# Filler matmuls on the tensor engine during the weight prologue and the first group

A Trainium2 kernel in raw Bass, reviewed for correctness before it was run.

## The reference

~~~python
import numpy as np
import jax
import jax.numpy as jnp
def _softmax(x, axis=-1):
    return jax.nn.softmax(x, axis=axis)
def _gelu(x):
    return jax.nn.gelu(x, approximate=True)
def _silu(x):
    return jax.nn.silu(x)
def _sigmoid(x):
    return jax.nn.sigmoid(x)
def _layernorm(x, axis=-1, eps=1e-05):
    m = jnp.mean(x, axis=axis, keepdims=True)
    v = jnp.var(x, axis=axis, keepdims=True)
    return (x - m) / jnp.sqrt(v + eps)
def _scatter_add(tgt, idx, src, axis=0):
    return tgt.at[idx].add(src)
def _segment_sum(src, seg, n):
    return jax.ops.segment_sum(src, seg, n)
kernel_name = 'mk_vit_tower_d1_tok_img768_r4_b78b77'
def setup_inputs(seed: int=0):
    np.random.seed(seed)
    _w = jnp.asarray
    def _rec_inputs():
        import jax
        import jax.numpy as jnp
        _rk = jax.random.key(seed)
        x = -0.000147625 + 0.999875 * jax.random.normal(jax.random.fold_in(_rk, 1), (64, 12, 224, 224), jnp.float32)
        return x
    x = _rec_inputs()
    def _L0_tok_setup():
        import jax, jax.numpy as jnp
        import numpy as np
        IMG = 224
        PATCH = 16
        EMBED = 192
        C = 12
        B = 64
        key = jax.random.key(seed)
        k1, k2 = jax.random.split(key)
        x = jax.random.normal(k1, (B, C, IMG, IMG), dtype=jnp.float32)
        channel_weights = jax.random.normal(k2, (C, EMBED), dtype=jnp.float32)
        return {'x': x, 'channel_weights': channel_weights}
    _L0_tok_all = _L0_tok_setup()
    _L0_tok_in = {k: v for k, v in _L0_tok_all.items() if k in ('channel_weights',)}
    del _L0_tok_all
    def _L0_attn_setup():
        import jax, jax.numpy as jnp
        import numpy as np
        import math
        D_MODEL = 192
        N_HEADS = 12
        B, L = (2, 512)
        ALPHA = 0.3
        key = jax.random.key(seed)
        ks = jax.random.split(key, 7)
        s = 0.02
        return {'x': jax.random.normal(ks[0], (B, L, D_MODEL), dtype=jnp.float32), 'Wqkv_w': jax.random.normal(ks[1], (D_MODEL, 3 * D_MODEL), dtype=jnp.float32) * s, 'Wqkv_b': jax.random.normal(ks[2], (3 * D_MODEL,), dtype=jnp.float32) * s, 'sel_w': jax.random.normal(ks[3], (D_MODEL, 2), dtype=jnp.float32) * s, 'sel_b': jax.random.normal(ks[4], (2,), dtype=jnp.float32) * s, 'out_w': jax.random.normal(ks[5], (D_MODEL, D_MODEL), dtype=jnp.float32) * s, 'out_b': jax.random.normal(ks[6], (D_MODEL,), dtype=jnp.float32) * s, 'temperature': jnp.ones((1,), dtype=jnp.float32) * (math.sqrt(D_MODEL) * ALPHA)}
    _L0_attn_all = _L0_attn_setup()
    _L0_attn_in = {k: v for k, v in _L0_attn_all.items() if k in ('Wqkv_w', 'Wqkv_b', 'sel_w', 'sel_b', 'out_w', 'out_b', 'temperature')}
    del _L0_attn_all
    def _L0_ffn_setup():
        import jax, jax.numpy as jnp
        import numpy as np
        B, S, D_IN, D_HID, D_OUT = (32, 128, 192, 768, 192)
        key = jax.random.key(seed)
        k1, k2, k3, k4 = jax.random.split(key, 4)
        init_k = float(np.sqrt(1.0 / D_IN))
        init_k2 = float(np.sqrt(1.0 / D_HID))
        x = jax.random.normal(k1, (B, S, D_IN), dtype=jnp.float32)
        in_weight = jax.random.uniform(k2, (D_HID, D_IN), dtype=jnp.float32, minval=-init_k, maxval=init_k)
        in_bias = jax.random.uniform(k3, (D_HID,), dtype=jnp.float32, minval=-init_k, maxval=init_k)
        out_weight = jax.random.uniform(k4, (D_HID, D_OUT), dtype=jnp.float32, minval=-init_k2, maxval=init_k2)
        return {'x': x, 'in_weight': in_weight, 'in_bias': in_bias, 'out_weight': out_weight}
    _L0_ffn_all = _L0_ffn_setup()
    _L0_ffn_in = {k: v for k, v in _L0_ffn_all.items() if k in ('in_weight', 'in_bias', 'out_weight')}
    del _L0_ffn_all
    return {'x': x, 'L0_tok_channel_weights': _L0_tok_in['channel_weights'], 'L0_attn_Wqkv_w': _L0_attn_in['Wqkv_w'], 'L0_attn_Wqkv_b': _L0_attn_in['Wqkv_b'], 'L0_attn_sel_w': _L0_attn_in['sel_w'], 'L0_attn_sel_b': _L0_attn_in['sel_b'], 'L0_attn_out_w': _L0_attn_in['out_w'], 'L0_attn_out_b': _L0_attn_in['out_b'], 'L0_attn_temperature': _L0_attn_in['temperature'], 'L0_ffn_in_weight': _L0_ffn_in['in_weight'], 'L0_ffn_in_bias': _L0_ffn_in['in_bias'], 'L0_ffn_out_weight': _L0_ffn_in['out_weight']}
def reference(x, L0_tok_channel_weights, L0_attn_Wqkv_w, L0_attn_Wqkv_b, L0_attn_sel_w, L0_attn_sel_b, L0_attn_out_w, L0_attn_out_b, L0_attn_temperature, L0_ffn_in_weight, L0_ffn_in_bias, L0_ffn_out_weight):
    import jax
    import jax.numpy as jnp
    def _L0_tok_ref(x, channel_weights):
        import jax, jax.numpy as jnp
        import numpy as np
        IMG = 224
        PATCH = 16
        EMBED = 192
        C = 12
        B = 64
        Bb, Cc, H, W = x.shape
        K = PATCH
        n = H // K
        pooled = x.reshape(Bb, Cc, n, K, n, K).sum(axis=(3, 5))
        out = jnp.einsum('bcij,ce->bije', pooled, channel_weights)
        return out.reshape(Bb, n * n, EMBED)
    def _L0_attn_ref(x, Wqkv_w, Wqkv_b, sel_w, sel_b, out_w, out_b, temperature):
        import jax, jax.numpy as jnp
        import numpy as np
        import math
        D_MODEL = 192
        N_HEADS = 12
        B, L = (2, 512)
        ALPHA = 0.3
        b, l, d = x.shape
        h = N_HEADS
        hd = d // h
        qkv = (x @ Wqkv_w + Wqkv_b).reshape(b, l, 3, h, hd)
        q, k_, v = (qkv[:, :, 0], qkv[:, :, 1], qkv[:, :, 2])
        scale = 1.0 / math.sqrt(hd)
        scores = jnp.einsum('bthd,bshd->bhts', q, k_ * scale)
        causal_mask = jnp.triu(jnp.full((l, l), -10000.0, dtype=scores.dtype), 1)
        attn = jax.nn.softmax(scores + causal_mask, axis=-1)
        ctx = jnp.einsum('bhts,bshd->bthd', attn, v).reshape(b, l, d)
        attn_output = ctx @ out_w + out_b
        selection = jax.nn.softmax((x @ sel_w + sel_b) / temperature, axis=-1)[..., 1:]
        k_sel = int(math.ceil(math.sqrt(l)))
        _, idx = jax.lax.top_k(selection[..., 0], k_sel)
        gated = attn_output * selection
        src = jnp.take_along_axis(gated, idx[..., None], axis=1)
        y = jax.vmap(lambda xb, ib, sb: xb.at[ib].add(sb))(x, idx, src)
        return y
    def _L0_ffn_ref(x, in_weight, in_bias, out_weight):
        import jax, jax.numpy as jnp
        import numpy as np
        B, S, D_IN, D_HID, D_OUT = (32, 128, 192, 768, 192)
        lead = x.shape[:-1]
        xt = x.reshape(-1, in_weight.shape[1])
        h = jax.nn.gelu(jnp.einsum('td,hd->th', xt, in_weight) + in_bias, approximate=False)
        out = jnp.einsum('th,ho->to', h, out_weight)
        return out.reshape(*lead, out_weight.shape[1])
    h = _L0_tok_ref(x, L0_tok_channel_weights)
    h = h + _L0_attn_ref(_layernorm(h, axis=-1), L0_attn_Wqkv_w, L0_attn_Wqkv_b, L0_attn_sel_w, L0_attn_sel_b, L0_attn_out_w, L0_attn_out_b, L0_attn_temperature)
    h = h + _L0_ffn_ref(_layernorm(h, axis=-1), L0_ffn_in_weight, L0_ffn_in_bias, L0_ffn_out_weight)
    return h
_drawn_inputs = setup_inputs
def setup_inputs(seed=0):
    import zlib
    import numpy as np
    out = dict(_drawn_inputs(seed))
    spreads = {}
    factors = {'L0_attn_Wqkv_w': 35.547,
     'L0_attn_Wqkv_b': 64.0,
     'L0_attn_sel_w': 34.818,
     'L0_attn_sel_b': 64.0,
     'L0_attn_out_w': 34.98,
     'L0_attn_out_b': 64.0,
     'L0_ffn_in_weight': 8.0,
     'L0_ffn_in_bias': 23.657,
     'L0_ffn_out_weight': 8.0}
    for name, (base, spread) in spreads.items():
        noise = np.random.default_rng([zlib.crc32(name.encode()), seed]).standard_normal(out[name].shape)
        drawn = base * np.exp(spread * noise) if base else spread * noise
        out[name] = jnp.asarray(drawn.astype(out[name].dtype))
    for name, factor in factors.items():
        out[name] = (out[name] * factor).astype(out[name].dtype)
    return out
~~~

## The kernel before

This version passed the check below.

Parts that the change does not touch are left out, as marked.

~~~python
import numpy as np
import concourse.bass as bass
from concourse import mybir
from contextlib import ExitStack
B, C, IMG, PATCH, D, HEADS, HID = 64, 12, 224, 16, 192, 12, 768
N = IMG // PATCH
T = N * N
HD = D // HEADS
KSEL = int(np.ceil(np.sqrt(T)))
GB = 4
NG = B // GB
BC = GB * C
SLOTS = GB * KSEL
HALF = T // 2
GT = GB * T
Z1 = BC
ZR = 64
PR = ZR
FR = PR + BC
AUX = 3
PF = BC + 1
TMC = 2 * BC + GB * AUX
FC = PR + TMC
W1 = C + 1
PAIRS = 8
WPART_OF = [0, 1, 2, 0, 1, 2, 0, 1]
SK = PAIRS * W1
DH = D // 2
HP = HEADS // 2
ROWS = 2 * SLOTS
ODD = 64
KM = ZR + SLOTS
PROWS = ODD + SLOTS
HT = HID // 128
HA = 4
FT = 7
FP = T // FT
OT = GB * FP
QR = 4
QB = QR * IMG
NQ = GB * C * IMG // QR // 128
TQ = 3
XT = NQ // TQ
NT = NG * XT
ADDED = (3,)
HALVED = (0, 5)
EARLY = (0,)
END = NG + 5
MM = HT + 1
NF1 = 2 * HT
EPS = 1e-5
NEG = -10000.0
COLS = {}
# ... lines 54 to 59 left out
NCOLS = _at
# ... lines 61 to 93 left out
def program(nc, x, cw, wqkv, bqkv, selw, selb, ow, ob, temp, w1t, b1, w2, consts, e48, e13r, out):
    f32, bf16, i32 = mybir.dt.float32, mybir.dt.bfloat16, mybir.dt.int32
    ALU, ACT, AX = mybir.AluOpType, mybir.ActivationFunctionType, mybir.AxisListType
# ... lines 97 to 99 left out
    scratch = nc.dram_tensor("patch_sums", (NG, 128, NQ * N), f32, kind="Internal").ap()
    sums_in = scratch.rearrange("g p q -> g (p q)").rearrange("g (r q) -> g r q", r=BC)
    with ExitStack() as ctx:
        def sb(name, shape, dt=f32):
            return ctx.enter_context(nc.sbuf_tensor(name, shape, dt))
        def ps(name):
            return ctx.enter_context(nc.psum_tensor(name, [128, 512], f32))
        def sem(name):
            return ctx.enter_context(nc.semaphore(name))
        K = sb("K", [128, NCOLS])
# ... lines 110 to 119 left out
        OB = sb("OB", [ZR, D])
# ... lines 121 to 123 left out
        TMR = sb("TMR", [PF, TMC])
# ... lines 125 to 128 left out
        X = [sb(f"X{k}", [128, TQ * QB // (2 if k in ADDED else 1)]) for k in range(XT)]
        R = sb("R", [128, 2, NQ * N])
        Praw = sb("Praw", [BC, 2, NQ * 128 * N // BC])
        Pt = sb("Pt", [BC, 2, T])
        P = [sb(f"P{i}", [PF, T]) for i in range(2)]
        FM = [sb(f"FM{i}", [KM, T]) for i in range(2)]
# ... lines 135 to 138 left out
        TS = sb("TS", [HALF, 2, 1 + GB])
# ... lines 140 to 144 left out
        F = [sb(f"F{i}", [HALF, 2, FC]) for i in range(2)]
        v26, d1, d2 = (sb(n, [HALF, 4 * GB, W1]) for n in ("v26", "d1", "d2"))
        SP = sb("SP", [HALF, 4 * GB, PAIRS, W1], bf16)
        Stk1 = [sb(f"Stk1_{i}", [SK, GT], bf16) for i in range(2)]
        Stk2 = [sb(f"Stk2_{i}", [SK, GT], bf16) for i in range(2)]
        act_sb = [sb(f"act{i}", [128, HT, GT]) for i in range(2)]
        ZY = sb("ZY", [FR, SLOTS])
        UB = sb("UB", [KM, HP, 2, SLOTS])
        Sm = sb("Sm", [ROWS, HP, T])
        mx, nm, rsum, rinv = (sb(n, [ROWS, HP]) for n in ("mx", "nm", "rsum", "rinv"))
        ET = sb("ET", [HALF, 2 * HP, ROWS])
# ... lines 156 to 162 left out
        XH = sb("XH", [DH + 1, 2, ROWS])
        actS = sb("actS", [128, HT, 2 * ODD])
        OS = [sb(f"OS{i}", [SLOTS, D]) for i in range(2)]
# ... lines 166 to 176 left out
        MvT = obuf[1][:, :, :].rearrange("p j t -> p (j t)")[0:HD, 0:HEADS * ZR].rearrange("p (h c) -> p h c", h=HEADS)
        psF, psA, psC = ps("psF"), ps("psA"), ps("psC")
        psO = [ps("psO0"), ps("psO1")]
        psS = ctx.enter_context(nc.psum_tensor("psS", [128, 3, 512], f32))
# ... lines 181 to 195 left out
        pool_P = Steps(sem("pool_token_sums"), "q01 q23 p")
        pe_A = Steps(sem("pe_tokens"), "tm zt sl st")
        dve_A = Steps(sem("dve_tokens"), "cp pr var ve z lr L D1 D0 den rden sel m8a mr1 m8b fx mr2 mk cs sr S S2")
        act_A = Steps(sem("act_tokens"), "fm e")
# ... lines 200 to 203 left out
        act_K = Steps(sem("act_stacks"), "H M L k1 k2")
        pe_K = Steps(sem("pe_stacks"), "tr1 tr2")
        pe_G = Steps(sem("pe_queries"), "ga u rs")
        act_G = Steps(sem("act_queries"), "rs")
        dve_G = Steps(sem("dve_queries"), "zy rm dm ix ds bs ub0 ub1")
        pe_S = Steps(sem("pe_attention"), "sc et g at")
        dve_S = Steps(sem("dve_attention"), "mx nm ri g0 g1 h1")
        act_S = Steps(sem("act_attention"), "e0 e1 e2 e3 e4 e5 n0 n1 n2 n3 n4 n5 t0 t1 t2")
        pe_C = Steps(sem("pe_chosen_ffn"), "xt fa fb f2")
        dve_C = Steps(sem("dve_chosen_ffn"), "bs ba ve xh os0 os1")
        act_C = Steps(sem("act_chosen_ffn"), "XH ga gb")
        ffn = " ".join(f"n{k}" for k in range(NF1))
        outs = " ".join(f"o{k}" for k in range(FT))
# ... lines 217 to 305 left out
        def _(sp):
# ... lines 307 to 314 left out
            def body(i, k):
                g = 4 * i + k - 1
                for t in (3, 0, 1, 2, 4, 5, 6) if isinstance(g, int) and g == 0 else range(XT):
                    if active(g + 1):
                        if exists(g) and not (isinstance(g, int) and g == 0 and t in ADDED):
                            sp.wait_ge(dve_L, XT * g + t + 1)
                        if t in ADDED and not exists(g):
                            sp.dma_start(X3, tile_in(g + 1, t).rearrange("o p q -> (o p) q")).then_inc(x_whole, 16)
                        elif t in ADDED:
# ... lines 324 to 326 left out
                    if not exists(g):
                        first_weights(t)
                    elif isinstance(g, int) and g == 0 and t == 1:
                        sp.dma_start(W2[:, :, :], w2.rearrange("(h p) e -> p h e", h=HT)).then_inc(w_out, 16)
            sp.dma_start(K[:, :], consts).then_inc(w_cw, 16)
# ... lines 332 to 337 left out
        def _(pool):
# ... lines 339 to 346 left out
            def sum_quarters(g, r):
# ... lines 348 to 354 left out
                pool.wait_ge(pool_P.sem, pool_P.at(g - 2, "q23"))
                pool.wait_ge(pe_A.sem, pe_A.at(g - 2, "tm"))
                pool.tensor_tensor(P[r][0:BC, :], Pt[:, 0, :], Pt[:, 1, :], ALU.add).then_inc(pool_P.sem, 1)
            def store_chosen(g, k, e, q):
# ... lines 359 to 371 left out
                    pool.tensor_tensor(v[:, 0, :, :, 0:C], v[:, 1, :, :, 0:C], by_c(n2["y"][:, :]), ALU.mult).then_inc(pool_K.sem, 1)
                elif part == "d1":
                    pool.wait_ge(act_K.sem, act_K.at(g, "H"))
                    pool.tensor_tensor(d1[:, :, :], v26[:, :, :], SP[:, :, 0, :], ALU.subtract).then_inc(pool_K.sem, 1)
                else:
                    pool.wait_ge(act_K.sem, act_K.at(g, "M"))
                    pool.tensor_tensor(d2[:, :, :], d1[:, :, :], SP[:, :, 3, :], ALU.subtract).then_inc(pool_K.sem, 1)
            plan = ("c:s:5 X:3:1 P:s:2 H:5:1 A:var2:2 K:v:2 K:d1:2 K:d2:2 H:0:0").split()
            def body(i, k):
                for what in plan:
                    stage, step, lag = what.split(":")
                    g, u = 4 * i + k - int(lag), (k - int(lag)) % 4
                    if not active(g) or (isinstance(g, int) and (g == 0 or g == 1 and stage in "PXH")):
                        continue
                    if stage == "X":
                        add_halves(g, int(step))
                    elif stage == "H":
                        halve(g, int(step), x_halved)
                    elif stage == "P":
                        sum_quarters(g, u % 2)
                    elif stage == "K":
                        stage_K(g, u, step)
                    elif stage == "A":
                        second_variance(pool, g)
                    elif u % 2:
                        for e in range(2):
                            store_chosen(g - 1 + e, u - 1 + e, e, pair_of(i, k, lag))
            for t in EARLY:
                halve(0, t, early)
            add_halves(1, 3)
            halve(1, 0, x_halved)
            for part in ("v", "d1", "d2"):
                stage_K(0, 0, part)
            halve(1, 5, x_halved)
            periods(body)
        @block.tensor
        def _(pe):
            def bias_first(k):
                return slice(0, DH + 1) if k == 0 else slice(0, DH)
            def weights():
                pe.wait_ge(w_cw, NW_CW * 16)
                pe.wait_ge(dve_W.sem, dve_W.at(0, "rp"))
                pe.matmul(psC[0:SK, 0:D], copies[:, 0:SK], cw0[:, :], start=True, stop=True)
                mm = pe.matmul(psA[0:FR, 0:D], copies[:, SK:SK + FR], cw0[:, :], start=True, stop=True)
                mm.then_inc(pe_W.sem, 1)
                pe.wait_ge(dve_W.sem, dve_W.at(0, "bw1"))
                for k in range(2):
                    mm = pe.transpose(psC[0:DH, k * SK:k * SK + SK], WcS[:, k * DH:k * DH + DH], kc("ident")[0:SK, 0:SK])
                mm.then_inc(pe_W.sem, 1)
                for k in range(2):
                    mm = pe.transpose(psA[0:DH, k * FR:k * FR + FR], WcR[:, k * DH:k * DH + DH], kc("ident")[0:FR, 0:FR])
                mm.then_inc(pe_W.sem, 1)
                pe.wait_ge(dve_W.sem, dve_W.at(0, "ws"))
                for k in range(2):
                    mm = pe.matmul(psO[0][0:BC, 0:BC], WT4[0:DH, k, 0:BC], WT4[0:DH, k, 0:BC], start=(k == 0), stop=(k == 1))
                mm.then_inc(pe_W.sem, 1)
                pe.wait_ge(w_sel, NW_SEL * 16)
                for k in range(2):
                    mm = pe.matmul(psO[1][0:ZR, 0:2], WT4[bias_first(k), k, 0:ZR], Wsel[bias_first(k), k, :],
                                   start=(k == 0), stop=(k == 1))
                mm.then_inc(pe_W.sem, 1)
                pe.wait_ge(w_ffn, NW_FFN * 16)
                for n in range(2):
                    for k in range(2):
                        mm = pe.matmul((psF, psC)[n][0:SK, 0:HID // 2], WST[bias_first(k), k, :],
                                       W1T[bias_first(k), k, n * HID // 2:(n + 1) * HID // 2], start=(k == 0), stop=(k == 1))
                mm.then_inc(pe_W.sem, 1)
                pe.wait_ge(w_att, NW_ATT * 16)
                pe.wait_ge(act_W.sem, act_W.at(0, "m1"))
                banks = [(psS[:, 0], psS[:, 1]), (psS[:, 2], psA[:, :]), (psC[:, :], psF[:, :])]
                for m in range(3):
                    for h in range(HEADS):
                        to = banks[m][h // HP][0:HD, (h % HP) * ZR:(h % HP) * ZR + ZR]
                        for k in range(2):
                            mm = pe.matmul(to, Wqkv[bias_first(k), k, m * D + h * HD:m * D + h * HD + HD],
                                           WT4[bias_first(k), k, 0:ZR], start=(k == 0), stop=(k == 1))
                    mm.then_inc(pe_W.sem, 1)
                    if m == 1:
                        spread_sums(0)
                        pe.wait_ge(act_W.sem, act_W.at(0, "k"))
                        step_A(0, 0, "tm")
            def spread_sums(g):
                pe.wait_ge(dve_L, XT * g + XT)
                pe.wait_ge(dve_W.sem, dve_W.at(0, "tmb"))
                pe.wait_ge(act_W.sem, act_W.at(0, "ini"))
                for bank, a, k, off, at, n, first, last in pieces():
                    mm = pe.matmul(spread_in(g)[bank][0:BC, at:at + n], pick[:, k, 2 - a:2 - a + BC], R[:, g, off:off + n],
                                   start=first, stop=last)
                mm.then_inc(pe_P, 1)
            def weights_attention():
                pe.wait_ge(act_W.sem, act_W.at(0, "v"))
                for h in range(HEADS):
                    mm = pe.matmul((psO[0] if h < HP else psO[1])[0:ZR, (h % HP) * ZR:(h % HP) * ZR + ZR],
                                   MqT[:, h, :], MkT[:, h, :], start=True, stop=True)
                mm.then_inc(pe_W.sem, 1)
                for h in range(HEADS):
                    j = h % HP
                    r = ZR * (h // HP)
                    mm = pe.matmul(psS[r:r + ZR, j // 2, (j % 2) * D:(j % 2) * D + D], MvT[:, h, :], Wo[:, h, :],
                                   start=True, stop=True)
                mm.then_inc(pe_W.sem, 1)
            def step_A(g, u, name):
                r = u % 2
                if name == "tm":
                    if isinstance(g, int) and g < 2:
                        pe.wait_ge(dve_P, 2 * g + 2)
                    else:
                        pe.wait_ge(pool_P.sem, pool_P.at(g - 2, "p"))
                    if exists(g - 1):
                        pe.wait_ge(dve_A.sem, dve_A.at(g - 1, "S2"))
                    for k in range(2):
                        mm = pe.matmul(psA[0:HALF, k * TMC:(k + 1) * TMC], P[r][:, k * HALF:(k + 1) * HALF], TMR[:, :],
                                       start=True, stop=True)
                elif name == "zt":
                    pe.wait_ge(dve_A.sem, dve_A.at(g, "z"))
                    by_itself(pe)
                    for k in range(2):
                        mm = pe.transpose(psA[0:ZR, k * HALF:(k + 1) * HALF], F[r][:, k, 0:ZR], kc("ident")[0:HALF, 0:HALF])
                elif name == "sl":
                    pe.wait_ge(dve_A.sem, dve_A.at(g, "sel"))
                    pe.wait_ge(act_K.sem, act_K.at(g, "k2"))
                    for k in range(2):
                        mm = pe.transpose(psA[0:GB, k * HALF:(k + 1) * HALF], TS[:, k, 1:1 + GB], kc("ident")[0:HALF, 0:HALF])
                else:
                    pe.wait_ge(dve_A.sem, dve_A.at(g, "sr"))
                    for k in range(2):
                        mm = pe.matmul(psA[0:HALF, 400 + k * GB:400 + (k + 1) * GB], srow[:, k * HALF:(k + 1) * HALF],
                                       kc("ident")[0:GB, 0:GB], start=True, stop=True)
                mm.then_inc(pe_A.sem, 1)
            def step_K(g, u, name):
# ... lines 502 to 511 left out
            def step_G(g, u, name):
                r = u % 2
                if name == "ga":
                    pe.wait_ge(dve_A.sem, dve_A.at(g, "S2"))
                    if exists(g - 1):
# ... lines 517 to 522 left out
                else:
                    pe.wait_ge(dve_G.sem, dve_G.at(g, "zy"))
                    by_itself(pe)
                    for h in range(HEADS):
                        mm = pe.matmul(psS[0:ZR, 1 + h // HP, (h % HP) * SLOTS:(h % HP + 1) * SLOTS], A4[:, h, :],
                                       ZY[0:ZR, :], start=True, stop=True)
                    mm.then_inc(pe_G.sem, 1)
                    pe.wait_ge(dve_G.sem, dve_G.at(g, "ix"))
                    mm = pe.matmul(psS[0:SLOTS, 0, D:2 * D], ZY[:, :], BW[:, :], start=True, stop=True)
                mm.then_inc(pe_G.sem, 1)
            def step_S(g, u, name):
                r = u % 2
                if name == "sc":
# ... lines 536 to 538 left out
                    for j in range(HP):
                        mm = pe.matmul(psS[0:ROWS, j // 2, (j % 2) * T:(j % 2 + 1) * T],
                                       UB[:, j, :, :].rearrange("p k s -> p (k s)"), FM[r][:, :], start=True, stop=True)
                elif name == "et":
                    pe.wait_ge(act_S.sem, act_S.at(g, "n5"))
                    for n in range(2 * HP):
                        k, j = n // HP, n % HP
                        mm = pe.transpose(psS[0:HALF, n // 4, (n % 4) * ROWS:(n % 4 + 1) * ROWS],
                                          Sm[:, j, k * HALF:(k + 1) * HALF], kc("ident")[0:ROWS, 0:ROWS])
                elif name == "g":
                    pe.wait_ge(act_S.sem, act_S.at(g, "t2"))
# ... lines 550 to 555 left out
            def step_at(g, j):
                if j == 0:
                    pe.wait_ge(dve_S.sem, dve_S.at(g, "g1"))
                    if isinstance(g, int) and g < 2:
                        pe.wait_ge(dve_W.sem, dve_W.at(0, "ob"))
                mm = pe.matmul(psS[0:SLOTS, 0, 0:D], G2[:, j, :], B2[:, j, :], start=(j == 0), stop=(j == HP - 1))
                if j == HP - 1:
                    mm.then_inc(pe_S.sem, 1)
            def step_C(q, name):
                if name == "xt":
                    pe.wait_ge(dve_C.sem, dve_C.at(q, "xh"))
                    by_itself(pe)
                    for k in range(2):
                        mm = pe.transpose(psC[0:DH, k * 128:k * 128 + PROWS], xh[:, k * DH:(k + 1) * DH],
                                          kc("ident")[0:PROWS, 0:PROWS])
                elif name in ("fa", "fb"):
                    pe.wait_ge(act_C.sem, act_C.at(q, "XH" if name == "fa" else "ga"))
                    for h in range(HA) if name == "fa" else range(HA, HT):
                        for k in range(2):
                            mm = pe.matmul(psC[:, (h % HA) * ROWS:(h % HA + 1) * ROWS], W1T[bias_first(k), k, h * 128:(h + 1) * 128],
                                           XH[bias_first(k), k, :], start=(k == 0), stop=(k == 1))
                else:
                    pe.wait_ge(act_C.sem, act_C.at(q, "gb"))
                    for h in range(HT):
                        mm = pe.matmul(psC[0:PROWS, 0:D], actS[:, h, 0:PROWS], W2[:, h, :], start=(h == 0), stop=(h == HT - 1))
                mm.then_inc(pe_C.sem, 1)
            def step_F1(g, u, n):
                if n == 0:
                    pe.wait_ge(act_K.sem, act_K.at(g, "k1"))
                    if isinstance(g, int) and g == 0:
                        pe.wait_ge(dve_W.sem, dve_W.at(0, "alM"))
                if exists(g if n else g - 1):
                    pe.wait_ge(act_F1.sem, act_F1.at(g if n else g - 1, f"n{(n - 1) % NF1}"))
                pe.matmul(psF[:, 0:GT // 2], M1S[:, (n // 2) * 128:(n // 2 + 1) * 128],
                          Stk1[u % 2][:, (n % 2) * (GT // 2):(n % 2 + 1) * (GT // 2)], start=True, stop=True).then_inc(pe_F1.sem, 1)
            def step_F2(g, u, i, m):
                to = psO[(i + u) % 2][0:OT, 0:D]
                if m == 0:
                    if i == 0 and isinstance(g, int) and g == 0:
                        pe.wait_ge(w_out, 16)
                        pe.wait_ge(dve_W.sem, dve_W.at(0, "alR"))
                    if i == 0:
                        pe.wait_ge(act_F1.sem, act_F1.at(g, f"n{NF1 - 1}"))
                    if exists(g if i >= 2 else g - 1):
                        pe.wait_ge(act_F2.sem, act_F2.at(g if i >= 2 else g - 1, f"o{(i - 2) % FT}"))
                if m < HT:
                    pe.matmul(to, act_sb[u % 2][:, m, i * OT:(i + 1) * OT], W2[:, m, :], start=(m == 0), stop=False)
                else:
                    if i == 0:
                        pe.wait_ge(act_K.sem, act_K.at(g, "k2"))
                    pe.matmul(to, Stk2[u % 2][:, i * OT:(i + 1) * OT], RS[:, :], start=False, stop=True).then_inc(pe_F2.sem, 1)
            first = ("K:tr1:1 K:tr2:1 f:0:1 A:sl:1 f:1:1 f:2:1 f:3:1 f:4:1 f:5:1 f:6:1 f:7:1 P:1:0 A:st:1 f:8:1 "
                     "f:9:1 A:tm:0 G:ga:1 f:10:1 f:11:1 o:0.0:1 o:0.1:1 o:0.2:1 G:u:1 o:1.0:1 o:1.1:1 o:1.2:1 "
                     "o:2.0:1 S:sc:1 o:2.1:1 o:2.2:1").split()
            plan = ("A:zt:1 o:1.1:2 o:1.2:2 o:2.0:2 o:2.1:2 S:et:2 o:2.2:2 o:3.0:2 o:3.1:2 S:g:2 o:3.2:2 K:tr1:1 "
                    "o:4.0:2 o:4.1:2 K:tr2:1 f:0:1 at:0:2 A:sl:1 at:1:2 o:4.2:2 f:1:1 at:2:2 f:2:1 o:5.0:2 f:3:1 "
                    "A:st:1 o:5.1:2 f:4:1 G:ga:1 f:5:1 o:5.2:2 f:6:1 G:u:1 f:7:1 o:6.0:2 C:xt:2 f:8:1 o:6.1:2 C:fa:2 "
                    "f:9:1 S:sc:1 f:10:1 o:6.2:2 f:11:1 C:fb:2 A:tm:0 o:0.0:1 o:0.1:1 o:0.2:1 C:f2:2 o:1.0:1").split()
            def body(i, k):
                for what in first if isinstance(i, int) and k == 1 else plan:
                    stage, step, lag = what.split(":")
                    g, u = 4 * i + k - int(lag), (k - int(lag)) % 4
                    if isinstance(g, int) and g == 0 and k == 2 and stage == "o" and step[0] in "12":
                        continue
                    if not active(g) or (step in ("tm", "zt") and isinstance(g, int) and g == 0):
                        continue
                    if stage == "P":
                        spread_sums(g)
                    elif stage == "C":
                        if u % 2:
                            step_C(pair_of(i, k, lag), step)
                    elif stage == "o":
                        for m in {0: (0, 1), 1: (2, 3), 2: (4, 5, 6)}[int(step[2])]:
                            step_F2(g, u, int(step[0]), m)
                    elif stage == "f":
                        step_F1(g, u, int(step))
                    elif stage == "at":
                        step_at(g, 2 * int(step))
                        step_at(g, 2 * int(step) + 1)
                    else:
                        {"A": step_A, "G": step_G, "K": step_K, "S": step_S}[stage](g, u, step)
            weights()
            step_A(0, 0, "zt")
            weights_attention()
            pe.wait_ge(act_W.sem, act_W.at(0, "b2"))
            periods(body)
        @block.scalar
        def _(act):
            def weights():
                act.dma_start(cw0[:, :], cw).then_inc(w_cw, 16)
                act.dma_start(WST[DH:DH + 1, 0, :], e13r).then_inc(w_cw, 16)
                act.dma_start(WT4[DH:DH + 1, 0, :], e48).then_inc(w_cw, 16)
                act.dma_start(Wsel[0:DH, :, :], selw.rearrange("(k d) n -> d k n", k=2)).then_inc(w_sel, 16)
                act.dma_start(Wsel[DH:DH + 1, 0, :], selb).then_inc(w_sel, 16)
                act.dma_start(temp_sb[:, :], temp.to_broadcast([ZR, 1])).then_inc(w_sel, 16)
                act.dma_start(W1T[DH:DH + 1, 0, :], b1).then_inc(w_ffn, 16)
                act.dma_start(Wqkv[DH:DH + 1, 0, :], bqkv).then_inc(w_att, 16)
            def constants_spread():
                act.wait_ge(w_cw, NW_CW * 16)
                act.wait_ge(dve_W.sem, dve_W.at(0, "ini"))
                for t in P:
                    act.activation(t[:, :], kc("f0", PF), ACT.Copy)
                act.activation(pick[:, :, 2:2 + BC].rearrange("p k (b a) -> p k b a", a=3)[:, :, :, 0],
                               kc("ident").rearrange("p (b k) -> p k b", k=8), ACT.Copy)
                act.activation(UB[ZR:KM, :, :, :], kc("ident")[ZR:KM, ZR:KM].unsqueeze(1).unsqueeze(1)
                               .broadcast_to([SLOTS, HP, 2, SLOTS]), ACT.Copy, scale=NEG)
                act.activation(identb[:, :], kc("ident"), ACT.Copy)
                act.activation(TS[:, :, 0], kc("tpos", HALF), ACT.Copy)
                act.activation(base[:, :], kc("row0", SLOTS), ACT.Copy).then_inc(act_W.sem, 1)
            def first_group():
                act.wait_ge(pe_W.sem, pe_W.at(0, "m1"))
                for k in range(2):
                    ins = act.activation(M1f[:, k * HID // 2:(k + 1) * HID // 2], (psF, psC)[k][0:SK, 0:HID // 2], ACT.Copy)
                ins.then_inc(act_W.sem, 1)
                banks = [(psS[:, 0], psS[:, 1]), (psS[:, 2], psA[:, :]), (psC[:, :], psF[:, :])]
                for m in range(3):
                    name, to = [("q", MqT), ("k", MkT), ("v", MvT)][m]
                    act.wait_ge(pe_W.sem, pe_W.at(0, name))
                    for k in range(2):
                        ins = act.activation(to[:, k * HP:(k + 1) * HP, :],
                                             banks[m][k][0:HD, 0:HP * ZR].rearrange("p (h c) -> p h c", h=HP), ACT.Copy)
                    ins.then_inc(act_W.sem, 1)
                step_A(0, 0, "fm")
                step_A(0, 0, "e")
# ... lines 680 to 700 left out
            def step_K(g, u, name):
                if name in "HML":
                    act.wait_ge(pool_K.sem, pool_K.at(g, {"H": "w", "M": "d1", "L": "d2"}[name]))
                    if name == "H" and exists(g - 1):
                        act.wait_ge(pe_K.sem, pe_K.at(g - 1, "tr2"))
                    src, n0, n1 = {"H": (v26, 0, 3), "M": (d1, 3, 6), "L": (d2, 6, 8)}[name]
                    act.activation(SP[:, :, n0:n1, :], src[:, :, :].unsqueeze(2).broadcast_to([HALF, 4 * GB, n1 - n0, W1]),
                                   ACT.Copy).then_inc(act_K.sem, 1)
                elif name == "k1":
                    act.wait_ge(pe_K.sem, pe_K.at(g, "tr1"))
                    if exists(g - 2):
                        act.wait_ge(pe_F1.sem, pe_F1.at(g - 2, f"n{NF1 - 1}"))
                    act.activation(by_tile(Stk1[u % 2]), tokens_by_tile(psA[:, :].bitcast(bf16)[0:SK, 0:GT]), ACT.Copy).then_inc(act_K.sem, 1)
                else:
                    act.wait_ge(pe_K.sem, pe_K.at(g, "tr2"))
                    if exists(g - 2):
                        act.wait_ge(pe_F2.sem, pe_F2.at(g - 2, f"o{FT - 1}"))
                    act.activation(by_tile(Stk2[u % 2]), tokens_by_tile(psA[:, :].bitcast(bf16)[0:SK, 0:GT]), ACT.Copy).then_inc(act_K.sem, 1)
            def step_R(g, u, name):
                r = u % 2
                if name == "st":
                    act.wait_ge(dve_L, XT * g + XT)
                    act.dma_start(scratch[bass.ds(g, 1)].rearrange("o p q -> (o p) q"), R[:, r, :]).then_inc(sums_out[r], 16)
# ... lines 724 to 731 left out
            def step_S(g, u, name):
# ... lines 733 to 742 left out
                else:
                    act.wait_ge(pe_S.sem, pe_S.at(g, "et"))
                    for n in range(3):
                        act.activation(ET[:, 4 * n:4 * n + 4, :], psS[0:HALF, n, 0:4 * ROWS]
                                       .rearrange("p (k s) -> p k s", k=4), ACT.Copy).then_inc(act_S.sem, 1)
            def step_C(q, name):
# ... lines 749 to 753 left out
                else:
                    act.wait_ge(pe_C.sem, pe_C.at(q, "fa" if name == "ga" else "fb"))
                    h0, h1_ = (0, HA) if name == "ga" else (HA, HT)
                    act.activation(actS[:, h0:h1_, :].rearrange("p h (e s) -> p h e s", e=2)[:, :, :, 0:SLOTS],
                                   psC[:, 0:(h1_ - h0) * ROWS].rearrange("p (h e s) -> p h e s", e=2, s=SLOTS),
                                   ACT.Gelu).then_inc(act_C.sem, 1)
            def step_F1(g, u, n):
                act.wait_ge(pe_F1.sem, pe_F1.at(g, f"n{n}"))
                if n == 0 and isinstance(g, int) and g == 0:
                    act.wait_ge(dve_W.sem, dve_W.at(0, "alM"))
                act.activation(act_sb[u % 2][:, n // 2, (n % 2) * (GT // 2):(n % 2 + 1) * (GT // 2)],
                               psF[:, 0:GT // 2], ACT.Gelu).then_inc(act_F1.sem, 1)
            def step_F2(g, u, i):
                act.wait_ge(pe_F2.sem, pe_F2.at(g, f"o{i}"))
                if i == 0 and exists(g - 2):
                    act.wait_ge(y_out[u % 2], landed(g - 2, u % 2))
                act.activation(obuf[u % 2][:, i, :], psO[(i + u) % 2][0:OT, 0:D], ACT.Copy).then_inc(act_F2.sem, 1)
                if i == FT - 1:
                    act.wait_ge(act_F2.sem, act_F2.at(g, f"o{i}"))
                    act.dma_start(og[bass.ds(g, 1)].rearrange("o p q -> (o p) q"),
                                  obuf[u % 2][:, :, :].rearrange("p i e -> p (i e)")).then_inc(y_out[u % 2], 16)
            first = ("K:k1:1 K:k2:1 f:0:1 f:1:1 f:2:1 f:3:1 f:4:1 f:5:1 f:6:1 f:7:1 f:8:1 f:9:1 f:10:1 f:11:1 "
                     "O:0:1 G:rs:1 O:1:1 S:e0:1 S:e1:1 S:e2:1 S:e3:1 S:e4:1 S:e5:1").split()
            plan = ("O:0:2 S:n:2 A:fm:1 O:1:2 A:e:1 S:t:2 K:H:1 K:M:1 O:2:2 K:L:1 K:k1:1 R:st:0 K:k2:1 f:0:1 O:3:2 "
                    "f:1:1 f:2:1 O:4:2 f:3:1 f:4:1 R:ld:0 f:5:1 O:5:2 f:6:1 f:7:1 G:rs:1 C:XH:2 f:8:1 f:9:1 C:ga:2 "
                    "f:10:1 O:6:2 f:11:1 C:gb:2 S:e0:1 S:e1:1 S:e2:1 S:e3:1 S:e4:1 S:e5:1").split()
            def body(i, k):
                for what in first if isinstance(i, int) and k == 1 else plan:
                    stage, step, lag = what.split(":")
                    g, u = 4 * i + k - int(lag), (k - int(lag)) % 4
                    if isinstance(g, int) and g == 0 and k == 2 and stage == "O" and step in "01":
                        continue
                    if not active(g) or (isinstance(g, int) and (stage == "R" and g < 2)):
                        continue
                    if stage == "C":
                        if u % 2:
                            step_C(pair_of(i, k, lag), step)
                    elif stage == "O":
                        step_F2(g, u, int(step))
                    elif stage == "f":
                        step_F1(g, u, int(step))
                    else:
                        {"A": step_A, "G": step_G, "K": step_K, "R": step_R, "S": step_S}[stage](g, u, step)
            weights()
            constants_spread()
# ... lines 799 to 801 left out
        def _(dve):
# ... lines 803 to 815 left out
            def weights_first():
                dve.wait_ge(w_cw, NW_CW * 16)
                dve.wait_ge(dve_W.sem, dve_W.at(0, "ini"))
                unit = kc("ident", C)
                dve.tensor_copy(copies[:, 0:SK].rearrange("p (n c) -> p n c", n=PAIRS),
                                unit[:, 0:W1].unsqueeze(1).broadcast_to([C, PAIRS, W1]))
# ... lines 822 to 845 left out
            def weights_tokens():
# ... lines 847 to 860 left out
                dve.wait_ge(dve_W.sem, dve_W.at(0, "s1"))
                dve.tensor_copy(TMR[0:BC, 0:BC], kc("ident")[0:BC, 0:BC]).then_inc(dve_W.sem, 1)
                aux = TMR[:, 2 * BC:TMC].rearrange("p (b c) -> p b c", c=AUX)
                dve.tensor_copy(aux[:, :, 2], kc("f0", PF)[:, 0:GB]).then_inc(dve_W.sem, 1)
# ... lines 865 to 893 left out
            def sum_tile(g, r, t):
                first = isinstance(g, int) and g == 0
                half = t in (EARLY if first else HALVED)
                if half and first:
                    dve.wait_ge(early[t], 1)
                elif half:
                    dve.wait_ge(x_halved[t], g)
                elif t in ADDED:
                    dve.wait_ge(x_whole if first else x_added[t], 16 if first else loaded(g - 1))
                else:
                    dve.wait_ge(x_in[t], loaded(g))
# ... lines 905 to 926 left out
            def stage_A(g, u, part):
# ... lines 928 to 930 left out
                if part == "var":
                    dve.wait_ge(pe_A.sem, pe_A.at(g, "tm"))
                    if exists(g - 2):
                        dve.wait_ge(pe_S.sem, pe_S.at(g - 2, "g"))
# ... lines 935 to 953 left out
                elif part == "sel":
# ... lines 955 to 958 left out
                    if exists(g - 1):
                        dve.wait_ge(pe_G.sem, pe_G.at(g - 1, "ga"))
                    dve.wait_ge(dve_A.sem, dve_A.at(g, "rden"))
                    dve.tensor_tensor(TS[:, :, 1:1 + GB], kb(Ex2[:, 1, :]), kb(sc["rden"][:, :]), ALU.mult).then_inc(dve_A.sem, 1)
                elif part == "top":
                    dve.wait_ge(pe_A.sem, pe_A.at(g, "sl"))
                    by_itself(dve)
                    dve.max(m8a[:, :], psA[0:GB, 0:T]).then_inc(dve_A.sem, 1)
# ... lines 967 to 983 left out
                else:
                    dve.wait_ge(pe_A.sem, pe_A.at(g, "st"))
                    col = psA[0:HALF, 400:400 + 2 * GB]
                    for d in range(2):
# ... lines 988 to 991 left out
            def stage_G(g, u, part):
                if part == "ga":
                    dve.wait_ge(pe_G.sem, pe_G.at(g, "ga"))
                    dve.tensor_tensor(ZY[:, :], psS[0:FR, 0, 0:SLOTS], kc("bmzy", FR), ALU.mult).then_inc(dve_G.sem, 1)
                    if exists(g - 2):
# ... lines 997 to 1005 left out
                    dve.tensor_reduce(dsel[:, :], dsm[:, :], AX.X, ALU.add).then_inc(dve_G.sem, 1)
                    dve.tensor_scalar(base[:, :], base[:, :], float(GT), None, ALU.add).then_inc(dve_G.sem, 1)
                else:
                    dve.wait_ge(pe_G.sem, pe_G.at(g, "u"))
# ... lines 1010 to 1111 left out
NW_CW = 4
NW_SEL = 3
NW_FFN = 2
NW_ATT = 3
def kernel(x, L0_tok_channel_weights, L0_attn_Wqkv_w, L0_attn_Wqkv_b, L0_attn_sel_w, L0_attn_sel_b, L0_attn_out_w,
# ... lines 1117 to 1131 left out
    args = [nc.dram_tensor(k, v.shape, mybir.dt.from_np(v.dtype), kind="ExternalInput").ap() for k, v in arrays.items()]
    args.append(nc.dram_tensor("out_0", (B, T, D), mybir.dt.float32, kind="ExternalOutput").ap())
# ... lines 1134 to 1136 left out
~~~

## The change

The change keeps the tensor engine busy through the stretches where it would idle waiting on DMA or on the scalar engine, so that its activity-gated clock stays at the full rate. A helper `keep_clock(n)` issues `n` identity-by-identity matmuls whose result nobody reads, into the 120 columns of `psF` that the first FFN layer leaves unused. Calls are placed in `weights()`, around `weights_attention()`, between the steps of the first group through a new `W` entry in `first`, and before the `et` and `g` steps of the trip with `k == 2`. No semaphore is added or counted differently, and no real operand changes.

~~~diff
--- before.py
+++ after.py
@@ -407,8 +407,11 @@
         @block.tensor
         def _(pe):
             def bias_first(k):
                 return slice(0, DH + 1) if k == 0 else slice(0, DH)
+            def keep_clock(n):
+                for _ in range(n):
+                    pe.matmul(psF[:, GT // 2:512], kc("ident"), kc("ident")[:, 0:512 - GT // 2], start=True, stop=True)
             def weights():
                 pe.wait_ge(w_cw, NW_CW * 16)
                 pe.wait_ge(dve_W.sem, dve_W.at(0, "rp"))
                 pe.matmul(psC[0:SK, 0:D], copies[:, 0:SK], cw0[:, :], start=True, stop=True)
@@ -429,14 +432,16 @@
                 for k in range(2):
                     mm = pe.matmul(psO[1][0:ZR, 0:2], WT4[bias_first(k), k, 0:ZR], Wsel[bias_first(k), k, :],
                                    start=(k == 0), stop=(k == 1))
                 mm.then_inc(pe_W.sem, 1)
+                keep_clock(8)
                 pe.wait_ge(w_ffn, NW_FFN * 16)
                 for n in range(2):
                     for k in range(2):
                         mm = pe.matmul((psF, psC)[n][0:SK, 0:HID // 2], WST[bias_first(k), k, :],
                                        W1T[bias_first(k), k, n * HID // 2:(n + 1) * HID // 2], start=(k == 0), stop=(k == 1))
                 mm.then_inc(pe_W.sem, 1)
+                keep_clock(16)
                 pe.wait_ge(w_att, NW_ATT * 16)
                 pe.wait_ge(act_W.sem, act_W.at(0, "m1"))
                 banks = [(psS[:, 0], psS[:, 1]), (psS[:, 2], psA[:, :]), (psC[:, :], psF[:, :])]
                 for m in range(3):
@@ -446,9 +451,11 @@
                             mm = pe.matmul(to, Wqkv[bias_first(k), k, m * D + h * HD:m * D + h * HD + HD],
                                            WT4[bias_first(k), k, 0:ZR], start=(k == 0), stop=(k == 1))
                     mm.then_inc(pe_W.sem, 1)
                     if m == 1:
+                        keep_clock(8)
                         spread_sums(0)
+                        keep_clock(14)
                         pe.wait_ge(act_W.sem, act_W.at(0, "k"))
                         step_A(0, 0, "tm")
             def spread_sums(g):
                 pe.wait_ge(dve_L, XT * g + XT)
@@ -603,10 +610,11 @@
                 else:
                     if i == 0:
                         pe.wait_ge(act_K.sem, act_K.at(g, "k2"))
                     pe.matmul(to, Stk2[u % 2][:, i * OT:(i + 1) * OT], RS[:, :], start=False, stop=True).then_inc(pe_F2.sem, 1)
-            first = ("K:tr1:1 K:tr2:1 f:0:1 A:sl:1 f:1:1 f:2:1 f:3:1 f:4:1 f:5:1 f:6:1 f:7:1 P:1:0 A:st:1 f:8:1 "
-                     "f:9:1 A:tm:0 G:ga:1 f:10:1 f:11:1 o:0.0:1 o:0.1:1 o:0.2:1 G:u:1 o:1.0:1 o:1.1:1 o:1.2:1 "
+            first = ("K:tr1:1 W:3:0 K:tr2:1 f:0:1 W:3:0 A:sl:1 f:1:1 W:2:0 f:2:1 W:2:0 f:3:1 W:2:0 f:4:1 W:2:0 f:5:1 "
+                     "W:2:0 f:6:1 W:2:0 f:7:1 P:1:0 A:st:1 f:8:1 W:2:0 f:9:1 A:tm:0 G:ga:1 f:10:1 W:2:0 f:11:1 W:2:0 "
+                     "o:0.0:1 o:0.1:1 o:0.2:1 G:u:1 o:1.0:1 o:1.1:1 o:1.2:1 "
                      "o:2.0:1 S:sc:1 o:2.1:1 o:2.2:1").split()
             plan = ("A:zt:1 o:1.1:2 o:1.2:2 o:2.0:2 o:2.1:2 S:et:2 o:2.2:2 o:3.0:2 o:3.1:2 S:g:2 o:3.2:2 K:tr1:1 "
                     "o:4.0:2 o:4.1:2 K:tr2:1 f:0:1 at:0:2 A:sl:1 at:1:2 o:4.2:2 f:1:1 at:2:2 f:2:1 o:5.0:2 f:3:1 "
                     "A:st:1 o:5.1:2 f:4:1 G:ga:1 f:5:1 o:5.2:2 f:6:1 G:u:1 f:7:1 o:6.0:2 C:xt:2 f:8:1 o:6.1:2 C:fa:2 "
@@ -616,8 +624,13 @@
                     stage, step, lag = what.split(":")
                     g, u = 4 * i + k - int(lag), (k - int(lag)) % 4
                     if isinstance(g, int) and g == 0 and k == 2 and stage == "o" and step[0] in "12":
                         continue
+                    if stage == "W":
+                        keep_clock(int(step))
+                        continue
+                    if k == 2 and step in ("et", "g"):
+                        keep_clock(6 if step == "et" else 4)
                     if not active(g) or (step in ("tm", "zt") and isinstance(g, int) and g == 0):
                         continue
                     if stage == "P":
                         spread_sums(g)
@@ -635,9 +648,11 @@
                     else:
                         {"A": step_A, "G": step_G, "K": step_K, "S": step_S}[stage](g, u, step)
             weights()
             step_A(0, 0, "zt")
+            keep_clock(3)
             weights_attention()
+            keep_clock(6)
             pe.wait_ge(act_W.sem, act_W.at(0, "b2"))
             periods(body)
         @block.scalar
         def _(act):
~~~

## The check

The check is the build for the chip, then a run in the instruction-level simulator with its race detector on. The run must end, and the outputs must be finite and agree with the reference within bounds. The ways it can end:

A. it passes
B. a data race: two accesses to the same memory (SBUF, PSUM or DRAM) that nothing orders, a PSUM bank conflict among them
C. a semaphore race: a wait that different increments can meet, or an increment or clear that is not ordered with a wait and can change what the wait sees
D. deadlock or hang: instructions wait on each other for ever, whether the build finds the cycle, the simulator stops, or the run times out
E. NaN or inf turns up in an output or on the way
F. wrong values: finite, but they differ from the reference by more than the check allows
G. a read of memory that was never written or still holds another tile's data, or an access out of bounds
H. the build refuses the kernel: no space, an operand or instruction that the hardware rules do not allow, or a check of the builder such as low-precision accumulation
I. the chip stops the program with an error

## The review, before the run

**Shape and operands.** GB=4 and T=196, so GT=784 and `psF[:, GT // 2:512]` is columns 392 to 511, 120 wide on 128 partitions. The moving operand `kc("ident")[:, 0:512 - GT // 2]` is also 120 wide, and the output stays in one bank. `K` is loaded under `w_cw`, and the PE passes `pe.wait_ge(w_cw, NW_CW * 16)` before the first filler. Safe.

**Values.** Nobody visibly reads columns 392:512 as real data. The m1 matmuls use 0:384 and `step_F1` uses 0:392. The v product uses 6·64=384 columns. `start=True` clears the written-bits of the whole bank, but no filler falls inside a visible psF accumulation pair. Each `n` of m1 closes its two `k` matmuls first, and `step_F1` is a single matmul. Wrong values look unlikely.

**Semaphores.** The fillers carry no `then_inc`, so all counts of `pe_W`, `pe_F1`, `pe_A` and `pe_S` are unchanged. No wait is added, so no cycle can form. The `W` branch is taken before `active(g)` and parses as stage, count, lag.

**Bank sharing.** psF is one 2 KiB bank per partition, and the fillers write all four quadrants of it. The Trainium skill's "PSUM — Partial Sum Buffer" says that a TensorE write and a ScalarE or VectorE read in the same bank and quadrant collide even on disjoint columns. Ordering is therefore owed per bank, not per column.

- **After m1.** `mm.then_inc(pe_W.sem, 1)` releases ACT, which runs `act.activation(M1f[...], (psF, psC)[k][0:SK, 0:HID // 2], ACT.Copy)` over partitions 0:104 of psF. The PE goes straight into `keep_clock(16)`. The wait on `act_W.at(0, "m1")` comes only after those 16 matmuls. Nothing orders the ACT read against them.
- **In `first`.** `step_F1` writes `psF[:, 0:392]` and increments `pe_F1`. ACT then runs Gelu on `psF[:, 0:GT // 2]`. The plan now reads `f:0:1 W:3:0`, `f:1:1 W:2:0` and so on, so two or three fillers write the bank while ACT reads it. The guard `pe.wait_ge(act_F1.sem, ...)` sits in the next `f` step, after the fillers. This recurs for most of the twelve steps.
- **After `zt`.** `keep_clock(3)` precedes the wait on `act_W.at(0, "v")` inside `weights_attention`. ACT's v copy out of psF is ordered before it only if the hidden path to `dve_A "z"` includes that copy.
- **`keep_clock(14)` after `spread_sums(0)`.** `spread_in(0)` is not shown. If it names psF, DVE's read of the sums is exposed as well.

The older code appears to respect banks. `step_F2` alternates `psO[(i + u) % 2]`, and `step_F1` waits for the preceding Gelu. The bank-0 matmul in `u` waits for `ix`, although its ZY operand is ready at `zy`.

**Places that hold.**
- The first `keep_clock(8)` precedes any visible psF producer.
- The one after m==1 follows the `m1` wait.
- `keep_clock(6)` after `weights_attention` follows the `v` wait.
- The fillers before `et` and `g` at k==2 are safe, because `o:0.0:1` in the trip before waits for `n11`, the last Gelu read of psF.
- Fillers against PE's own psF writes are on one in-order engine.

**Least trusted place.** `keep_clock(16)` after the m1 increment, and every `W` directly after an `f` step. Each starts exactly when ACT is released to read the same bank. Only a detector that compares bytes alone would let these through, since 392:512 is disjoint from 0:392.

Chances: A 0.23, B 0.69, C 0.01, D 0.01, E 0.01, F 0.02, G 0.01, H 0.01, I 0.01.

Forecast: B

## The result

The version failed with a data race.

~~~text
PsumBankConflict: PSUM bank conflict (core 0): Activation READ(psF) and the earlier PE WRITE(psF) both use PSUM bank 0, partitions 0-31, and nothing orders them: the earlier instruction is PE instruction #32 and engine Activation is only synchronized with PE instructions through #22. Two engines may not access one 2048-byte PSUM bank within the same 32-partition quadrant at the same time, reads included and whether or not their bytes overlap (here partitions 0-127 on PE and 0-103 on Activation): the bank is one single-ported RAM per partition and the hardware does not arbitrate. On trn2 the NEFF runs to completion and NRT reports TRAINIUM_NC_ERROR_TYPE_PSUM_COLLISION (NRT_EXEC_COMPLETED_WITH_ERR, code 1004), a colliding read can return corrupted data and a colliding Activation or DVE write is mostly dropped; measured for every pairing of a PE write, an Activation read or write and a DVE read or write in one block, clean across quadrants and across banks. Order the two with a semaphore wait, or put them on different banks. (neuron-cc's scheduler fences such pairs, in a pass concourse does not run; Tile serializes the accesses to each PSUM bank.)
Prior Instruction I-1410 :  PE Matmult out=[dt.float32@psF_set+392:[[512, 128], [1, 120]]] in=[dt.float32@K_set:[[905, 128], [1, 120]], dt.float32@K_set:[[905, 128], [1, 128]]] start_tensor_calc=True stop_tensor_calc=True tile_size=(128, 128) tile_position=(0, 0) 
Current Instruction I-4601 : ACT Activation wait:S[pe_weights]>=6 out=[dt.float32@act0_set:[[4704, 104], [1, 384]]] in=[dt.float32@psF_set:[[512, 104], [1, 384]], 0, 1, 0] func=ActivationFunctionType.Copy 
~~~

## The repair

A later version passed the same check. Against the failing version:

~~~diff
--- before.py
+++ after.py
@@ -402,21 +402,21 @@
             halve(1, 0, x_halved)
             for part in ("v", "d1", "d2"):
                 stage_K(0, 0, part)
             halve(1, 5, x_halved)
             periods(body)
         @block.tensor
         def _(pe):
             def bias_first(k):
                 return slice(0, DH + 1) if k == 0 else slice(0, DH)
-            def keep_clock(n):
+            def keep_clock(n, bank):
                 for _ in range(n):
-                    pe.matmul(psF[:, GT // 2:512], kc("ident"), kc("ident")[:, 0:512 - GT // 2], start=True, stop=True)
+                    pe.matmul(bank[:, 0:128], kc("ident"), kc("ident"), start=True, stop=True)
             def weights():
                 pe.wait_ge(w_cw, NW_CW * 16)
                 pe.wait_ge(dve_W.sem, dve_W.at(0, "rp"))
                 pe.matmul(psC[0:SK, 0:D], copies[:, 0:SK], cw0[:, :], start=True, stop=True)
                 mm = pe.matmul(psA[0:FR, 0:D], copies[:, SK:SK + FR], cw0[:, :], start=True, stop=True)
                 mm.then_inc(pe_W.sem, 1)
                 pe.wait_ge(dve_W.sem, dve_W.at(0, "bw1"))
                 for k in range(2):
                     mm = pe.transpose(psC[0:DH, k * SK:k * SK + SK], WcS[:, k * DH:k * DH + DH], kc("ident")[0:SK, 0:SK])
@@ -427,40 +427,40 @@
                 pe.wait_ge(dve_W.sem, dve_W.at(0, "ws"))
                 for k in range(2):
                     mm = pe.matmul(psO[0][0:BC, 0:BC], WT4[0:DH, k, 0:BC], WT4[0:DH, k, 0:BC], start=(k == 0), stop=(k == 1))
                 mm.then_inc(pe_W.sem, 1)
                 pe.wait_ge(w_sel, NW_SEL * 16)
                 for k in range(2):
                     mm = pe.matmul(psO[1][0:ZR, 0:2], WT4[bias_first(k), k, 0:ZR], Wsel[bias_first(k), k, :],
                                    start=(k == 0), stop=(k == 1))
                 mm.then_inc(pe_W.sem, 1)
-                keep_clock(8)
+                keep_clock(8, psS[:, 2])
                 pe.wait_ge(w_ffn, NW_FFN * 16)
                 for n in range(2):
                     for k in range(2):
                         mm = pe.matmul((psF, psC)[n][0:SK, 0:HID // 2], WST[bias_first(k), k, :],
                                        W1T[bias_first(k), k, n * HID // 2:(n + 1) * HID // 2], start=(k == 0), stop=(k == 1))
                 mm.then_inc(pe_W.sem, 1)
-                keep_clock(16)
+                keep_clock(16, psS[:, 2])
                 pe.wait_ge(w_att, NW_ATT * 16)
                 pe.wait_ge(act_W.sem, act_W.at(0, "m1"))
                 banks = [(psS[:, 0], psS[:, 1]), (psS[:, 2], psA[:, :]), (psC[:, :], psF[:, :])]
                 for m in range(3):
                     for h in range(HEADS):
                         to = banks[m][h // HP][0:HD, (h % HP) * ZR:(h % HP) * ZR + ZR]
                         for k in range(2):
                             mm = pe.matmul(to, Wqkv[bias_first(k), k, m * D + h * HD:m * D + h * HD + HD],
                                            WT4[bias_first(k), k, 0:ZR], start=(k == 0), stop=(k == 1))
                     mm.then_inc(pe_W.sem, 1)
                     if m == 1:
-                        keep_clock(8)
+                        keep_clock(8, psF)
                         spread_sums(0)
-                        keep_clock(14)
+                        keep_clock(14, psF)
                         pe.wait_ge(act_W.sem, act_W.at(0, "k"))
                         step_A(0, 0, "tm")
             def spread_sums(g):
                 pe.wait_ge(dve_L, XT * g + XT)
                 pe.wait_ge(dve_W.sem, dve_W.at(0, "tmb"))
                 pe.wait_ge(act_W.sem, act_W.at(0, "ini"))
                 for bank, a, k, off, at, n, first, last in pieces():
                     mm = pe.matmul(spread_in(g)[bank][0:BC, at:at + n], pick[:, k, 2 - a:2 - a + BC], R[:, g, off:off + n],
                                    start=first, stop=last)
@@ -606,36 +606,36 @@
                     if exists(g if i >= 2 else g - 1):
                         pe.wait_ge(act_F2.sem, act_F2.at(g if i >= 2 else g - 1, f"o{(i - 2) % FT}"))
                 if m < HT:
                     pe.matmul(to, act_sb[u % 2][:, m, i * OT:(i + 1) * OT], W2[:, m, :], start=(m == 0), stop=False)
                 else:
                     if i == 0:
                         pe.wait_ge(act_K.sem, act_K.at(g, "k2"))
                     pe.matmul(to, Stk2[u % 2][:, i * OT:(i + 1) * OT], RS[:, :], start=False, stop=True).then_inc(pe_F2.sem, 1)
             first = ("K:tr1:1 W:3:0 K:tr2:1 f:0:1 W:3:0 A:sl:1 f:1:1 W:2:0 f:2:1 W:2:0 f:3:1 W:2:0 f:4:1 W:2:0 f:5:1 "
-                     "W:2:0 f:6:1 W:2:0 f:7:1 P:1:0 A:st:1 f:8:1 W:2:0 f:9:1 A:tm:0 G:ga:1 f:10:1 W:2:0 f:11:1 W:2:0 "
+                     "W:2:0 f:6:1 W:2:0 f:7:1 P:1:0 A:st:1 f:8:1 w:2:0 f:9:1 A:tm:0 G:ga:1 f:10:1 w:2:0 f:11:1 w:2:0 "
                      "o:0.0:1 o:0.1:1 o:0.2:1 G:u:1 o:1.0:1 o:1.1:1 o:1.2:1 "
                      "o:2.0:1 S:sc:1 o:2.1:1 o:2.2:1").split()
             plan = ("A:zt:1 o:1.1:2 o:1.2:2 o:2.0:2 o:2.1:2 S:et:2 o:2.2:2 o:3.0:2 o:3.1:2 S:g:2 o:3.2:2 K:tr1:1 "
                     "o:4.0:2 o:4.1:2 K:tr2:1 f:0:1 at:0:2 A:sl:1 at:1:2 o:4.2:2 f:1:1 at:2:2 f:2:1 o:5.0:2 f:3:1 "
                     "A:st:1 o:5.1:2 f:4:1 G:ga:1 f:5:1 o:5.2:2 f:6:1 G:u:1 f:7:1 o:6.0:2 C:xt:2 f:8:1 o:6.1:2 C:fa:2 "
                     "f:9:1 S:sc:1 f:10:1 o:6.2:2 f:11:1 C:fb:2 A:tm:0 o:0.0:1 o:0.1:1 o:0.2:1 C:f2:2 o:1.0:1").split()
             def body(i, k):
                 for what in first if isinstance(i, int) and k == 1 else plan:
                     stage, step, lag = what.split(":")
                     g, u = 4 * i + k - int(lag), (k - int(lag)) % 4
                     if isinstance(g, int) and g == 0 and k == 2 and stage == "o" and step[0] in "12":
                         continue
-                    if stage == "W":
-                        keep_clock(int(step))
+                    if stage in ("W", "w"):
+                        keep_clock(int(step), psC if stage == "W" else psO[0])
                         continue
                     if k == 2 and step in ("et", "g"):
-                        keep_clock(6 if step == "et" else 4)
+                        keep_clock(6 if step == "et" else 4, psC)
                     if not active(g) or (step in ("tm", "zt") and isinstance(g, int) and g == 0):
                         continue
                     if stage == "P":
                         spread_sums(g)
                     elif stage == "C":
                         if u % 2:
                             step_C(pair_of(i, k, lag), step)
                     elif stage == "o":
                         for m in {0: (0, 1), 1: (2, 3), 2: (4, 5, 6)}[int(step[2])]:
@@ -643,21 +643,21 @@
                     elif stage == "f":
                         step_F1(g, u, int(step))
                     elif stage == "at":
                         step_at(g, 2 * int(step))
                         step_at(g, 2 * int(step) + 1)
                     else:
                         {"A": step_A, "G": step_G, "K": step_K, "S": step_S}[stage](g, u, step)
             weights()
             step_A(0, 0, "zt")
-            keep_clock(3)
+            keep_clock(3, psS[:, 0])
             weights_attention()
-            keep_clock(6)
+            keep_clock(6, psC)
             pe.wait_ge(act_W.sem, act_W.at(0, "b2"))
             periods(body)
         @block.scalar
         def _(act):
             def weights():
                 act.dma_start(cw0[:, :], cw).then_inc(w_cw, 16)
                 act.dma_start(WST[DH:DH + 1, 0, :], e13r).then_inc(w_cw, 16)
                 act.dma_start(WT4[DH:DH + 1, 0, :], e48).then_inc(w_cw, 16)
                 act.dma_start(Wsel[0:DH, :, :], selw.rearrange("(k d) n -> d k n", k=2)).then_inc(w_sel, 16)
~~~

## Which parts matter

Each of these was run through the same check:

- the repair without its part at lines 615 to 615 (from `"W:2:0 f:6:1 W:2:0 f:7:1 P:1:0 A:st:1 f:8:1 W:2:0 f:9:1 A:tm:0 G:ga:1 `) of the failing version: failed with a data race ("PsumBankConflict: PSUM bank conflict (core 0): DVE READ(psC) and the earlier PE WRITE(psC) both use PSUM bank 2, partitions 0-31, and nothing orders them: the earlier instruction is PE instruction #242 and engine DVE is only synchronized with PE instructions through #237. Two engines may not access one 2048-byte PSUM bank within the same 32-partition quadrant at the same time, reads included and whether or not their bytes overlap (here partitions 0-127 on PE and 0-47 on DVE): the bank is one single-ported RAM per partition and the hardware does not arbit")

## Why

The cause is in `weights()`. The four m1 matmuls fill `psF` and `psC`, and the last one does `mm.then_inc(pe_W.sem, 1)`. The added `keep_clock(16)` follows at once. The PE's wait for the reader, `pe.wait_ge(act_W.sem, act_W.at(0, "m1"))`, comes only after those sixteen matmuls. ACT, released by the increment, runs the Copy from `(psF, psC)[k][0:SK, 0:HID // 2]`. For k=0 that reads `psF` while the fillers write `psF[:, GT // 2:512]`.

The message can be counted out.

- `pe_W` is incremented after the first pair of matmuls, the two pairs of transposes, the pair behind the `ws` wait, the selection pair and m1. So m1 is the sixth increment, which matches `wait:S[pe_weights]>=6`.
- Counting only matmuls and transposes, those first five steps are PE #1 to #10. `keep_clock(8)` is #11 to #18, m1 is #19 to #22, and `keep_clock(16)` is #23 to #38.
- "Only synchronized with PE instructions through #22" is therefore the last m1 matmul. Instruction #32 is the tenth of the sixteen fillers.
- The printed operands agree: the write is `psF_set+392`, 120 columns, and the read is 104 partitions by 384 columns.

The bytes are disjoint, since 392:512 does not meet 0:384. The bank is the same, and so are the quadrants.

The tool reported one pair. By code, the same fault recurs in `first`. Ten of the twelve `f` steps are followed directly by a `W`, so fillers write `psF` while ACT's Gelu reads it. The `act_F1` wait stands only in the next `f` step, or for the last one in `o:0.0`. No run shows these conflicts alone.

The repair gives `keep_clock` a bank. The change that removes the reported pair is `keep_clock(16, psS[:, 2])`. No ACT or DVE reader of that bank is visible before the k matmuls fill it. Sending `W` to `psC` and `w` to `psO[0]` removes the Gelu pairs. These changes cure the conflict rather than hide it, because the fillers no longer touch the bank being read.

The split between `W` and `w` matters once `W` uses `psC`, as the run without line 615 shows. With `psC` still used after `P:1:0`, DVE's read of `psC` on partitions 0-47 conflicts. Its width of 48 partitions equals BC, the height of the `spread_sums` output. If #237 is the last matmul of `spread_sums(1)`, then `st` is #238 and #239, `f:8` is #240, and #242 is the second filler after `f:8`. That starting point is inferred, since `pieces()` is left out. This conflict belongs to the choice of `psC` in the repair. The failing version's fillers never wrote `psC`.

The calls around `spread_sums(0)` remain in `psF` in the passing version. They follow the `m1` wait and precede the v matmuls, so they were not at fault. Widening the filler to columns 0:128 plays no part in ordering.

Not settled:

- `keep_clock(3)` after `zt` was in `psF` ahead of the v wait. Whether `z` already orders ACT's v copy lies in omitted code.
- Moving the first `keep_clock(8)`, the `keep_clock(6)` after `weights_attention` and the `et`/`g` fillers looks unnecessary by code. Leaving them in `psF` was not run.

## On a chip

Likely yes. By the Trainium skill's "PSUM — Partial Sum Buffer", a TensorE write and a ScalarE read overlapping in one bank and quadrant raise PSUM_COLLISION (status 1004) even on disjoint columns, and a colliding read mostly returns wrong data, so `M1f` could be corrupted. The code places the fillers directly behind the increment that releases the read, so overlap is likely. No chip run is shown.

## The review in hindsight

The review was right in letter and in place. The deciding step was to owe ordering "per bank, not per column", and then to read the order of three lines: the m1 increment, `keep_clock(16)`, and the `act_W` "m1" wait. It named that call as the least trusted place, and the tool reported exactly that pair.

It also named the `W` entries after `f` steps, which the code supports and the repair moves out of `psF`. Its doubt about `keep_clock(14)` hung on the hidden `spread_in(0)`. The passing version keeps those fillers in `psF`, over columns 0:128, which closes that doubt. Its list of places that hold includes three that the repair moved anyway, and no run contradicts it there.

One looseness is the 0.23 left on a pass, for a detector that compares bytes alone. The check's list names a PSUM bank conflict among the data races.

## What to carry to other kernels

A dummy matmul is a real PSUM write. For each one added, find every reader or writer of that bank on another engine that does not wait for the dummy or a later PE matmul, and check that the PE waits for each of them, directly or through another engine, before the dummy rather than after it.

Unused columns of a busy bank give no protection: order PSUM by bank and 32-partition quadrant. When moving such work to another bank, check its readers at every place in the schedule, because a bank free early in a list can be busy later, as `psC` was after `P:1:0`.
